# A change to a kernel

A Trainium2 kernel in Tile. Each change is traced through the code before it is run; then its result is given, and at the end why.

## The inputs

The reference program's inputs, by name, type and shape:

~~~text
L0_attn_a_x: float32 [1, 4096, 256]
L0_attn_a_Wq: float32 [256, 256]
L0_attn_a_Wk: float32 [256, 256]
L0_attn_a_Wv: float32 [256, 256]
L0_attn_a_Wo: float32 [256, 256]
L0_attn_a_bo: float32 [256]
L0_attn_a_denom_bias: float32 [1, 16, 1, 1]
L0_attn_b_q_proj_weight: float32 [256, 256]
L0_attn_b_k_proj_weight: float32 [256, 256]
L0_attn_b_v_proj_weight: float32 [256, 256]
L0_attn_b_o_proj_weight: float32 [256, 256]
L0_ffn_phi_w: float32 [2048, 256]
L0_ffn_phi_b: float32 [2048]
L0_ffn_expert_w: float32 [64, 256, 256]
L0_ffn_expert_b: float32 [64, 256]
~~~

## The kernel

This version passes the check below.

~~~python
from collections import deque
from contextlib import ExitStack
import concourse.bass as bass
import concourse.tile as tile
from concourse import mybir
from concourse.bass import ds, ts
from concourse.masks import make_causal_mask, make_identity
from concourse._compat import with_exitstack
F32 = mybir.dt.float32
F32R = mybir.dt.float32r
BF16 = mybir.dt.bfloat16
AF = mybir.ActivationFunctionType
ALU = mybir.AluOpType
AX = mybir.AxisListType
PSUM = bass.MemoryType.PSUM
DRAM = bass.MemoryType.DRAM
P = 128
S = 4096
D = 256
NT = S // P
QB = 512
NQB = S // QB
H = 16
HD = 16
HG = 4
NG = H // HG
E = 2048
NEXP = 64
SLOT = 32
NEC = E // P
EPS = 1e-5
NEG = -1e30
def _bc(ap, shape):
    return ap.to_broadcast(shape)
class _Net:
    def __init__(self, tc, x, ident, identb, maskb, maskbT, eps):
        self.tc, self.nc = tc, tc.nc
        self.x, self.ident, self.eps = x, ident, eps
        self.identb, self.maskb, self.maskbT = identb, maskb, maskbT
    def stats(self, sp, wp):
        nc = self.nc
        mv = sp.tile([P, NT, 2], F32, name="mv")
        for t in range(NT):
            st = wp.tile([P, 6], F32, name="st")
            nc.vector.bn_stats(st, self.x[:, t, :])
            nc.vector.bn_aggr(mv[:, t, :], st)
        rstd = sp.tile([P, NT], F32, name="rstd")
        nc.scalar.activation(rstd, mv[:, :, 1], AF.Sqrt, bias=self.eps)
        nc.vector.reciprocal(rstd, rstd)
        return mv, rstd
    def layer_norm(self, xnT, xn):
        tc, nc = self.tc, self.nc
        with ExitStack() as ctx:
            sp = ctx.enter_context(tc.tile_pool(name="ln_s", bufs=1))
            wp = ctx.enter_context(tc.tile_pool(name="ln_w", bufs=4))
            pp = ctx.enter_context(tc.tile_pool(name="ln_p", bufs=4, space=PSUM))
            mv, rstd = self.stats(sp, wp)
            for t2 in range(NT // 2):
                y = xn[:, 2 * t2 : 2 * t2 + 2, :]
                pt = pp.tile([P, 2, 2, P], F32, name="pt")
                for i in range(2):
                    t = 2 * t2 + i
                    nc.vector.tensor_scalar(
                        y[:, i, :], self.x[:, t, :], mv[:, t, 0:1], rstd[:, t : t + 1],
                        ALU.subtract, ALU.mult,
                    )
                    for c in range(2):
                        nc.tensor.transpose(pt[:, c, i, :], y[:, i, ts(c, P)], self.ident)
                nc.scalar.copy(
                    xnT[:, :, ts(t2, 2 * P)], pt.rearrange("p c i t -> p c (i t)")
                )
    def attention(self, wqT, wkT, wvT, woT, bo=None, db=None):
        tc, nc, x = self.tc, self.nc, self.x
        ident = self.ident
        with ExitStack() as ctx:
            cp = ctx.enter_context(tc.tile_pool(name="at_c", bufs=1))
            dp = ctx.enter_context(tc.tile_pool(name="at_d", bufs=1, space=DRAM))
            wq = cp.tile([P, 2, D], F32, name="wq")
            wk = cp.tile([P, 2, D], F32, name="wk")
            wv = cp.tile([P, 2, D], F32, name="wv")
            wo = cp.tile([P, 2, D], F32, name="wo")
            for t, w in ((wq, wqT), (wk, wkT), (wv, wvT), (wo, woT)):
                nc.sync.dma_start(t, w.rearrange("(c p) o -> p c o", p=P))
            nc.gpsimd.tensor_scalar_mul(wq, wq, 0.25)
            nrs = []
            for n in range(2):
                nr = cp.tile([P, 4, 2, 64], F32, name=f"nr{n}")
                nc.gpsimd.memset(nr, 0.0)
                nrs.append(nr)
            ones = []
            for p in range(2):
                f = cp.tile([P, P], F32, name=f"onef{p}")
                nc.gpsimd.memset(f, 0.0)
                for h2 in range(2):
                    for l in range(2):
                        nc.gpsimd.affine_select(
                            out=f, in_=f, compare_op=ALU.not_equal, fill=1.0,
                            base=-(64 * h2 + 2 * l + p), pattern=[[0, P]], channel_multiplier=1,
                        )
                o = cp.tile([P, P], F32R, name=f"one{p}")
                nc.vector.tensor_copy(o, f)
                ones.append(o)
            if db is not None:
                edb = cp.tile([P, NG], F32, name="edb")
                dbv = db.rearrange("(g j) -> j g", j=HG)
                for j in range(HG):
                    nc.sync.dma_start(edb[ts(j, 32), :], dbv[j].unsqueeze(0).to_broadcast([32, NG]))
                nc.scalar.activation(edb, edb, AF.Exp)
            if bo is not None:
                bot = cp.tile([P, D], F32, name="bot")
                nc.sync.dma_start(bot, bo.rearrange("(o d) -> o d", o=1).partition_broadcast(P))
            VW = HD + 1
            va = cp.tile([P, NT, H * VW + 16], F32, name="va")
            nc.gpsimd.memset(va[:, :, H * VW :], 0.0)
            vah = va[:, :, 0 : H * VW].rearrange("p t (h e) -> p t h e", e=VW)
            nc.gpsimd.memset(vah[:, :, :, HD : HD + 1], 1.0)
            sp1 = ctx.enter_context(tc.tile_pool(name="at_s1", bufs=1))
            wp = ctx.enter_context(tc.tile_pool(name="at_w", bufs=2))
            yp = ctx.enter_context(tc.tile_pool(name="at_y", bufs=4))
            mv, rstd = self.stats(sp1, yp)
            kp = ctx.enter_context(tc.tile_pool(name="at_k", bufs=10))
            qp = ctx.enter_context(tc.tile_pool(name="at_q", bufs=3))
            qmp = ctx.enter_context(tc.tile_pool(name="at_qm", bufs=2))
            prp = ctx.enter_context(tc.tile_pool(name="at_pr", bufs=5))
            sp = ctx.enter_context(tc.tile_pool(name="at_s", bufs=3))
            psc = ctx.enter_context(tc.tile_pool(name="at_psc", bufs=3, space=PSUM))
            pso = ctx.enter_context(tc.tile_pool(name="at_pso", bufs=1, space=PSUM))
            psm = ctx.enter_context(tc.tile_pool(name="at_psm", bufs=1, space=PSUM))
            kd, qd, ad = {}, {}, {}
            ks, qs, qms = {}, {}, {}
            units = [(g, b) for g in range(NG) for b in range(NQB)]
            def prelim(b):
                xb = wp.tile([P, 2, QB], F32, name="xb")
                kd[b] = dp.tile([H, 2, HD, QB], F32R, name=f"kd{b}")
                qd[b] = dp.tile([H, 2, HD, QB], F32R, name=f"qd{b}")
                def norm(t2):
                    ps = psm.tile([P, 2, 2, P], F32, name="psm")
                    for i in range(2):
                        t = 4 * b + 2 * t2 + i
                        y = yp.tile([P, D], F32, name="y")
                        nc.gpsimd.tensor_scalar(
                            y, x[:, t, :], mv[:, t, 0:1], rstd[:, t : t + 1],
                            ALU.subtract, ALU.mult,
                        )
                        for c in range(2):
                            nc.tensor.transpose(ps[:, c, i, :], y[:, ts(c, P)], ident)
                        if bo is not None:
                            nc.gpsimd.tensor_tensor(x[:, t, :], x[:, t, :], bot, ALU.add)
                    nc.scalar.copy(
                        xb[:, :, ts(t2, 2 * P)], ps.rearrange("p c i t -> p c (i t)")
                    )
                def split(w, cc, dst):
                    ps = psm.tile([P, QB], F32, name="psm")
                    for c in range(2):
                        nc.tensor.matmul(
                            ps, w[:, c, ts(cc, P)], xb[:, c, :], start=c == 0, stop=c == 1
                        )
                    hi = wp.tile([P, QB], F32R, name="hi")
                    lo = wp.tile([P, QB], F32R, name="lo")
                    nc.scalar.copy(hi, ps)
                    nc.vector.tensor_tensor(lo, ps, hi.bitcast(F32), ALU.subtract)
                    for l, part in enumerate((hi, lo)):
                        nc.sync.dma_start(
                            dst[ts(cc, 8), l].bitcast(F32), part.bitcast(F32)
                        )
                def values(t2):
                    ps = psm.tile([P, 2, D], F32, name="psm")
                    for i in range(2):
                        for c in range(2):
                            nc.tensor.matmul(
                                ps[:, i, :], xb[:, c, ts(2 * t2 + i, P)], wv[:, c, :],
                                start=c == 0, stop=c == 1,
                            )
                    for i in range(2):
                        nc.scalar.copy(
                            vah[:, 4 * b + 2 * t2 + i, :, 0:HD],
                            ps[:, i, :].rearrange("p (h e) -> p h e", e=HD),
                        )
                out = [lambda t2=t2: norm(t2) for t2 in range(2)]
                out += [lambda cc=cc: split(wk, cc, kd[b]) for cc in range(2)]
                out += [lambda cc=cc: split(wq, cc, qd[b]) for cc in range(2)]
                out += [lambda t2=t2: values(t2) for t2 in range(2)]
                return out
            def load(u):
                g, b = units[u]
                k = kp.tile([P, 2, QB], F32R, name="k")
                q = qp.tile([P, 2, QB], F32R, name="q")
                for p in range(2):
                    for h2 in range(2):
                        h = HG * g + 2 * p + h2
                        nc.sync.dma_start(
                            k[ts(h2, 64), p, :].bitcast(F32),
                            kd[b][h].bitcast(F32).rearrange("l e t -> (l e) t")
                            .unsqueeze(0).to_broadcast([2, 32, QB]),
                        )
                        for l in range(2):
                            nc.sync.dma_start(
                                q[ds(64 * h2 + 32 * l, 32), p, :].bitcast(F32),
                                qd[b][h, l].bitcast(F32).unsqueeze(0)
                                .to_broadcast([2, HD, QB]),
                            )
                ks[u], qs[u] = k, q
            def steps_a(u):
                g, b = units[u]
                q = qs[u]
                mx = sp.tile([P, 4, HG, NQB], F32, name="mx")
                for i in range(4):
                    for kb in range(b + 1):
                        last = kb == b
                        w = (i + 1) * P if last else QB
                        k = ks[u - b + kb]
                        for p in range(2):
                            sc = psc.tile([P, 2, QB], F32, name="sc")
                            for h2 in range(2):
                                hs = ts(h2, 64)
                                nc.tensor.matmul(
                                    sc[:, h2, 0:w], q[hs, p, ts(i, P)], k[hs, p, 0:w],
                                    start=True, stop=not last,
                                )
                            if last:
                                for h2 in range(2):
                                    nc.tensor.matmul(
                                        sc[:, h2, ts(i, P)], self.identb, self.maskb,
                                        start=False, stop=True,
                                    )
                            nc.vector.tensor_reduce(
                                mx[:, i, ts(p, 2), kb : kb + 1], sc[:, :, 0:w], AX.X, ALU.max
                            )
                            yield
                ng = sp.tile([P, 4, HG], F32, name="ng")
                nc.vector.tensor_reduce(
                    ng, mx[:, :, :, 0 : b + 1], AX.X, ALU.max, negate=True
                )
                nr = nrs[u % 2]
                for p in range(2):
                    nc.vector.tensor_copy(nr[:, :, :, p].bitcast(F32R), ng[:, :, ts(p, 2)])
                    nc.vector.tensor_tensor(
                        nr[:, :, :, 2 + p], ng[:, :, ts(p, 2)], nr[:, :, :, p], ALU.subtract
                    )
                ps = psm.tile([P, QB], F32, name="psm")
                for i in range(4):
                    nc.tensor.transpose(
                        ps[:, ts(i, P)],
                        nr[:, i].rearrange("p h c -> p (h c)"),
                        ident,
                    )
                qm = qmp.tile([P, QB], F32R, name="qm")
                nc.scalar.copy(qm, ps)
                qms[u] = qm
            def steps_b(u, side):
                g, b = units[u]
                q, qm = qs[u], qms.pop(u)
                o = pso.tile([P, QB], F32, name="o")
                nk = 4 * (b + 1)
                waiting = deque()
                def weigh():
                    kt, off, pbs = waiting.popleft()
                    for j in range(HG):
                        nc.tensor.matmul(
                            o[ds(32 * j, 32), off:QB], va[:, kt, ds((HG * g + j) * VW, 32)],
                            pbs[j // 2][:, j % 2, off:QB],
                            start=kt == 0, stop=kt == nk - 1,
                        )
                for kt in range(nk):
                    diag = kt >= 4 * b
                    off = (kt - 4 * b) * P if diag else 0
                    k = ks[u - b + kt // 4]
                    pbs = []
                    for p in range(2):
                        sc = psc.tile([P, 2, QB], F32, name="sc")
                        for h2 in range(2):
                            hs = ts(h2, 64)
                            nc.tensor.matmul(
                                sc[:, h2, off:QB], k[hs, p, ts(kt % 4, P)], q[hs, p, off:QB],
                                start=True, stop=False,
                            )
                        for h2 in range(2):
                            hs = ts(h2, 64)
                            nc.tensor.matmul(
                                sc[:, h2, off:QB], ones[p][hs, :], qm[hs, off:QB],
                                start=False, stop=not diag,
                            )
                        if diag:
                            for h2 in range(2):
                                nc.tensor.matmul(
                                    sc[:, h2, ds(off, P)], self.identb, self.maskbT,
                                    start=False, stop=True,
                                )
                        pb = prp.tile([P, 2, QB], F32, name="pb")
                        nc.scalar.activation(pb[:, :, off:QB], sc[:, :, off:QB], AF.Exp)
                        pbs.append(pb)
                        if p == 1:
                            waiting.append((kt, off, pbs))
                            if len(waiting) > 1:
                                weigh()
                        yield
                while waiting:
                    weigh()
                ot = wp.tile([P, QB], F32, name="ot")
                nc.scalar.copy(ot, o)
                side.extend(epilogue(u, ot))
            def epilogue(u, ot):
                g, b = units[u]
                if g == 0:
                    ad[b] = dp.tile([2 * P, QB], F32, name=f"ad{b}")
                d16 = sp.tile([P, 16], F32, name="d16")
                dd = dp.tile([P, 16], F32, name="dd", bufs=2)
                rb = wp.tile([P, QB], F32, name="rb")
                nc.sync.dma_start(
                    d16, ot[HD:P:32, :].rearrange("j (c s) -> j c s", s=16)
                )
                def invert():
                    if db is not None:
                        nc.vector.tensor_scalar(d16, d16, edb[:, g : g + 1], None, ALU.add)
                    nc.vector.reciprocal(d16, d16)
                    nc.sync.dma_start(dd, d16)
                    nc.sync.dma_start(
                        rb,
                        dd.rearrange("(j c) s -> j (c s)", j=HG).unsqueeze(1)
                        .to_broadcast([HG, 32, QB]),
                    )
                def divide():
                    on = wp.tile([P, QB], F32, name="on")
                    nc.gpsimd.tensor_tensor(on, ot, rb, ALU.mult)
                    for j in range(HG):
                        nc.sync.dma_start(
                            ad[b][ds((HG * g + j) * HD, HD), :], on[ds(32 * j, HD), :]
                        )
                back = {}
                def fetch():
                    ao = wp.tile([P, 2, QB], F32, name="ao")
                    nc.sync.dma_start(ao, ad[b].rearrange("(c p) t -> p c t", p=P))
                    back[0] = ao
                def project(i2):
                    ps = psm.tile([P, 2, D], F32, name="psm")
                    for i in range(2):
                        for c in range(2):
                            nc.tensor.matmul(
                                ps[:, i, :], back[0][:, c, ts(2 * i2 + i, P)], wo[:, c, :],
                                start=c == 0, stop=c == 1,
                            )
                    xs = x[:, ds(4 * b + 2 * i2, 2), :]
                    nc.vector.tensor_tensor(xs, ps, xs, ALU.add)
                idle = lambda: None
                out = [idle, invert, idle, idle, divide]
                if g == NG - 1:
                    out += [fetch, idle, idle, lambda: project(0), lambda: project(1)]
                return out
            side = deque()
            def drain():
                while side:
                    side.popleft()()
            for b in range(2):
                for f in prelim(b):
                    f()
                load(b)
            for _ in steps_a(0):
                pass
            for u, (g, b) in enumerate(units):
                if g == 0 and b + 2 < NQB:
                    side.extend(prelim(b + 2))
                    side.append(lambda u=u: load(u + 2))
                elif u + 2 < len(units):
                    load(u + 2)
                if u + 1 < len(units):
                    sa, na = steps_a(u + 1), 8 * (units[u + 1][1] + 1)
                else:
                    sa, na = iter(()), 0
                nb = 8 * (b + 1)
                sb = steps_b(u, side)
                done_a = 0
                for n in range(nb):
                    while done_a < min(na, -(-na * (n + 1) // (nb - 2))):
                        next(sa)
                        done_a += 1
                    if done_a == na:
                        for _ in sa:
                            pass
                    next(sb)
                    if n % 2 and side:
                        side.popleft()()
                for _ in sa:
                    pass
                for _ in sb:
                    pass
                if u + 2 < len(units):
                    while u + 2 not in qs:
                        side.popleft()()
            drain()
    def experts(self, phiT, phi_b, ew, eb, out=None):
        tc, nc, x = self.tc, self.nc, self.x
        with ExitStack() as ctx:
            cp = ctx.enter_context(tc.tile_pool(name="ff_c", bufs=1))
            phi = cp.tile([P, 2, E], F32, name="phi")
            for c in range(2):
                nc.sync.dma_start(phi[:, c, :], phiT[ts(c, P), :])
            phb = cp.tile([P, E], F32, name="phb")
            nc.sync.dma_start(phb, phi_b.rearrange("(o e) -> o e", o=1).partition_broadcast(P))
            xnT = cp.tile([P, 2, S], F32, name="xnT")
            ys = cp.tile([P, NEC, D], F32, name="ys")
            mean = cp.tile([P, P], F32, name="mean")
            nc.gpsimd.memset(mean, 1.0 / D)
            with ExitStack() as c2:
                mp = c2.enter_context(tc.tile_pool(name="ff_m", bufs=1))
                ewp = c2.enter_context(tc.tile_pool(name="ff_ew", bufs=2))
                xt = mp.tile([P, 2, E], F32, name="xt")
                with tc.tile_pool(name="ff_xn", bufs=1) as xp:
                    xn = xp.tile([P, NT, D], F32, name="xn")
                    self.layer_norm(xnT, xn)
                    self._dispatch(phi, phb, xnT, xn, xt)
                self._expert_products(xt, mean, ew, eb, ewp, ys)
            self._combine(phi, phb, xnT, ys, out)
    def _dispatch(self, phi, phb, xnT, xn, xt):
        tc, nc = self.tc, self.nc
        EH = E // 2
        NH = NEXP // 2
        with ExitStack() as ctx:
            wp = ctx.enter_context(tc.tile_pool(name="fd_w", bufs=3))
            sp = ctx.enter_context(tc.tile_pool(name="fd_s", bufs=3))
            pl = ctx.enter_context(tc.tile_pool(name="fd_l", bufs=2, space=PSUM))
            pa = ctx.enter_context(tc.tile_pool(name="fd_a", bufs=1, space=PSUM))
            def logits(h, t):
                lg = pl.tile([P, EH], F32, name="lg")
                for c in range(2):
                    for n in range(2):
                        nc.tensor.matmul(
                            lg[:, ts(n, 512)], xnT[:, c, ts(t, P)],
                            phi[:, c, ds(h * EH + n * 512, 512)], start=c == 0, stop=c == 1,
                        )
                l = wp.tile([P, NH, SLOT], F32, name="l")
                lf = l.rearrange("p n s -> p (n s)")
                nc.vector.tensor_tensor(lf, lg, phb[:, ts(h, EH)], ALU.add)
                m = sp.tile([P, NH], F32, name="m")
                nc.vector.tensor_reduce(m, l, AX.X, ALU.max)
                nc.gpsimd.tensor_tensor(
                    l, l, _bc(m.unsqueeze(2), [P, NH, SLOT]), ALU.subtract
                )
                nc.scalar.activation(lf, lf, AF.Exp)
                s = sp.tile([P, NH], F32, name="s")
                nc.vector.tensor_reduce(s, l, AX.X, ALU.add)
                nc.vector.reciprocal(s, s)
                nc.gpsimd.tensor_tensor(l, l, _bc(s.unsqueeze(2), [P, NH, SLOT]), ALU.mult)
                return lf
            for h in range(2):
                acc = [
                    [pa.tile([P, 512], F32, name=f"acc{d}{n}") for n in range(2)] for d in range(2)
                ]
                nxt = logits(h, 0)
                for t in range(NT):
                    lf = nxt
                    if t + 1 < NT:
                        nxt = logits(h, t + 1)
                    for d in range(2):
                        for n in range(2):
                            nc.tensor.matmul(
                                acc[d][n], xn[:, t, ts(d, P)], lf[:, ts(n, 512)],
                                start=t == 0, stop=t == NT - 1,
                            )
                for d in range(2):
                    for n in range(2):
                        nc.vector.tensor_scalar(
                            xt[:, d, ds(h * EH + n * 512, 512)], acc[d][n],
                            -33000.0, 65000.0, ALU.max, ALU.min,
                        )
    def _expert_products(self, xt, mean, ew, eb, ewp, ys):
        tc, nc = self.tc, self.nc
        with ExitStack() as ctx:
            ep = ctx.enter_context(tc.tile_pool(name="fe_c", bufs=1))
            wp = ctx.enter_context(tc.tile_pool(name="fe_w", bufs=2))
            rp = ctx.enter_context(tc.tile_pool(name="fe_r", bufs=4))
            pp = ctx.enter_context(tc.tile_pool(name="fe_p", bufs=2, space=PSUM))
            py = ctx.enter_context(tc.tile_pool(name="fe_y", bufs=2, space=PSUM))
            ebt = ep.tile([P, NEC, D], F32, name="ebt")
            for j in range(4):
                nc.sync.dma_start(
                    ebt[ds(32 * j, 32), :, :],
                    eb.rearrange("(o c j) h -> j o c h", o=1, j=4)[j].partition_broadcast(32),
                )
            rs = []
            for n in range(4):
                xs = xt[:, :, ts(n, 512)]
                mu = pp.tile([P, 512], F32, name="mu")
                for d in range(2):
                    nc.tensor.matmul(mu, mean, xs[:, d, :], start=d == 0, stop=d == 1)
                sq = wp.tile([P, 2, 512], F32, name="sq")
                for d in range(2):
                    nc.vector.tensor_tensor(xs[:, d, :], xs[:, d, :], mu, ALU.subtract)
                    nc.gpsimd.tensor_tensor(sq[:, d, :], xs[:, d, :], xs[:, d, :], ALU.mult)
                var = pp.tile([P, 512], F32, name="var")
                for d in range(2):
                    nc.tensor.matmul(var, mean, sq[:, d, :], start=d == 0, stop=d == 1)
                r = rp.tile([P, 512], F32, name="r")
                nc.scalar.activation(r, var, AF.Sqrt, bias=self.eps)
                rs.append(r)
            for n in range(4):
                xs = xt[:, :, ts(n, 512)]
                nc.vector.reciprocal(rs[n], rs[n])
                for d in range(2):
                    nc.vector.tensor_tensor(xs[:, d, :], xs[:, d, :], rs[n], ALU.mult)
                nc.scalar.activation(xs, xs, AF.Tanh)
            for ec in range(NEC):
                w = ewp.tile([P, 4, 2, D], F32, name="w")
                nc.sync.dma_start(w, ew[ts(ec, 4)].rearrange("n (c p) h -> p n c h", p=P))
                y = py.tile([P, D], F32, name="y")
                for j in range(4):
                    for c in range(2):
                        nc.tensor.matmul(
                            y[ds(32 * j, 32), :], xt[:, c, ds(ec * P + 32 * j, 32)], w[:, j, c, :],
                            start=c == 0, stop=c == 1,
                        )
                nc.vector.tensor_tensor(ys[:, ec, :], y, ebt[:, ec, :], ALU.add)
    def _combine(self, phi, phb, xnT, ys, out):
        tc, nc, x = self.tc, self.nc, self.x
        with ExitStack() as ctx:
            wp = ctx.enter_context(tc.tile_pool(name="fc_w", bufs=3))
            sp = ctx.enter_context(tc.tile_pool(name="fc_s", bufs=3))
            tp = ctx.enter_context(tc.tile_pool(name="fc_t", bufs=2))
            pl = ctx.enter_context(tc.tile_pool(name="fc_l", bufs=2, space=PSUM))
            pt = ctx.enter_context(tc.tile_pool(name="fc_p", bufs=2, space=PSUM))
            po = ctx.enter_context(tc.tile_pool(name="fc_o", bufs=2, space=PSUM))
            def weights(t):
                l = wp.tile([P, E], F32, name="l")
                for h in range(2):
                    lg = pl.tile([P, E // 2], F32, name="lg")
                    for c in range(2):
                        for n in range(2):
                            nc.tensor.matmul(
                                lg[:, ts(n, 512)], xnT[:, c, ts(t, P)],
                                phi[:, c, ds(h * (E // 2) + n * 512, 512)],
                                start=c == 0, stop=c == 1,
                            )
                    cs = ts(h, E // 2)
                    nc.vector.tensor_tensor(l[:, cs], lg, phb[:, cs], ALU.add)
                ln = l.rearrange("p (n s) -> p n s", s=SLOT)
                by_slot = l.rearrange("p (n s) -> p s n", s=SLOT)
                m = sp.tile([P, SLOT], F32, name="m")
                nc.vector.tensor_reduce(m, by_slot, AX.X, ALU.max)
                nc.gpsimd.tensor_tensor(
                    ln, ln, _bc(m.unsqueeze(1), [P, NEXP, SLOT]), ALU.subtract
                )
                nc.scalar.activation(l, l, AF.Exp)
                s = sp.tile([P, SLOT], F32, name="s")
                nc.vector.tensor_reduce(s, by_slot, AX.X, ALU.add)
                nc.vector.reciprocal(s, s)
                nc.gpsimd.tensor_tensor(ln, ln, _bc(s.unsqueeze(1), [P, NEXP, SLOT]), ALU.mult)
                return l
            nxt = weights(0)
            for t in range(NT):
                l = nxt
                if t + 1 < NT:
                    nxt = weights(t + 1)
                lT = tp.tile([P, NEC, P], F32, name="lT")
                for e4 in range(NEC // 4):
                    ps = pt.tile([P, 4, P], F32, name="ps")
                    for i in range(4):
                        nc.tensor.transpose(ps[:, i, :], l[:, ts(4 * e4 + i, P)], self.ident)
                    if e4 % 2:
                        nc.vector.tensor_copy(lT[:, ts(e4, 4), :], ps)
                    else:
                        nc.scalar.copy(lT[:, ts(e4, 4), :], ps)
                o = po.tile([P, D], F32, name="o")
                for ec in range(NEC):
                    nc.tensor.matmul(
                        o, lT[:, ec, :], ys[:, ec, :], start=ec == 0, stop=ec == NEC - 1
                    )
                nc.vector.tensor_tensor(x[:, t, :], o, x[:, t, :], ALU.add)
                if out is not None:
                    nc.sync.dma_start(out[ts(t, P), :], x[:, t, :])
@with_exitstack
def kernel_body(
    ctx: ExitStack,
    tc: tile.TileContext,
    x_in: bass.AP,
    a_wqT: bass.AP,
    a_wkT: bass.AP,
    a_wvT: bass.AP,
    a_woT: bass.AP,
    a_bo: bass.AP,
    a_db: bass.AP,
    b_wqT: bass.AP,
    b_wkT: bass.AP,
    b_wvT: bass.AP,
    b_woT: bass.AP,
    phiT: bass.AP,
    phi_b: bass.AP,
    ew: bass.AP,
    eb: bass.AP,
    out: bass.AP,
):
    nc = tc.nc
    cp = ctx.enter_context(tc.tile_pool(name="const", bufs=1))
    x = cp.tile([P, NT, D], F32, name="x")
    xv = x_in.rearrange("(t p) d -> p t d", p=P)
    for i in range(8):
        nc.sync.dma_start(x[:, ts(i, 4), :], xv[:, ts(i, 4), :])
    ident = cp.tile([P, P], F32, name="ident")
    make_identity(nc, ident)
    identb = cp.tile([P, P], BF16, name="identb")
    nc.vector.tensor_copy(identb, ident)
    maskf = cp.tile([P, P], F32, name="maskf")
    make_causal_mask(nc, maskf, NEG)
    maskb = cp.tile([P, P], BF16, name="maskb")
    nc.vector.tensor_copy(maskb, maskf)
    maskfT = cp.tile([P, P], F32, name="maskfT")
    nc.gpsimd.memset(maskfT, 0.0)
    nc.gpsimd.affine_select(
        out=maskfT, in_=maskfT, compare_op=ALU.is_ge, fill=NEG,
        base=0, pattern=[[1, P]], channel_multiplier=-1,
    )
    maskbT = cp.tile([P, P], BF16, name="maskbT")
    nc.vector.tensor_copy(maskbT, maskfT)
    eps = cp.tile([P, 1], F32, name="eps")
    nc.gpsimd.memset(eps, EPS)
    net = _Net(tc, x, ident, identb, maskb, maskbT, eps)
    net.attention(a_wqT, a_wkT, a_wvT, a_woT, a_bo, a_db)
    net.experts(phiT, phi_b, ew, eb)
    net.attention(b_wqT, b_wkT, b_wvT, b_woT)
    net.experts(phiT, phi_b, ew, eb, out)
_INS = [
    ("L0_attn_a_x", "rows"),
    ("L0_attn_a_Wq", "T"),
    ("L0_attn_a_Wk", "T"),
    ("L0_attn_a_Wv", "T"),
    ("L0_attn_a_Wo", "T"),
    ("L0_attn_a_bo", ""),
    ("L0_attn_a_denom_bias", "flat"),
    ("L0_attn_b_q_proj_weight", "T"),
    ("L0_attn_b_k_proj_weight", "T"),
    ("L0_attn_b_v_proj_weight", "T"),
    ("L0_attn_b_o_proj_weight", "T"),
    ("L0_ffn_phi_w", "T"),
    ("L0_ffn_phi_b", ""),
    ("L0_ffn_expert_w", ""),
    ("L0_ffn_expert_b", ""),
]
def kernel(**inputs):
    import numpy as _np
    import concourse.bacc as _bacc
    import concourse.tile as _tile
    from concourse import mybir as _mybir
    from concourse.bass_utils import run_bass_kernel_spmd as _run
    nc = _bacc.Bacc("TRN2", target_bir_lowering=False, num_devices=1)
    arrays, args = {}, []
    for name, how in _INS:
        a = _np.asarray(inputs[name])
        if how == "T":
            a = a.T
        elif how == "rows":
            a = a.reshape(S, D)
        elif how == "flat":
            a = a.reshape(-1)
        a = _np.ascontiguousarray(a)
        arrays[f"in_{name}_dram"] = a
        args.append(nc.dram_tensor(f"in_{name}_dram", a.shape, _mybir.dt.from_np(a.dtype), kind="ExternalInput").ap())
    args.append(nc.dram_tensor("out_0_dram", (S, D), _mybir.dt.float32, kind="ExternalOutput").ap())
    with _tile.TileContext(nc) as tc:
        kernel_body(tc, *args)
    r = _run(nc, [arrays], core_ids=[0])
    return r.results[0]["out_0_dram"].reshape(1, S, D)
~~~

## The check

Each version is built for the chip and then run in the instruction-level simulator with its race detector on. The run must end, and the outputs must be finite and agree with the reference within bounds. A version can fail by a data race, a semaphore race, a deadlock, NaN or inf, wrong values, a read of memory that it has not written, or a refusal by the build. The simulator fills memory that was never written with NaN and refuses most reads of bytes that still belong to an earlier tile. Tile gives a tile its slot at its first write; tiles of one tag take their slots in the order in which the code first writes them, while other ready work may be reordered; a deadlock over slots is found when the kernel is built. The race detector takes semaphore waits and drains, with what follows from them, as order. Queue order serves between TensorE's matmuls and transposes, except in the row-tile case below; on another engine it does not order a compute instruction's write after an earlier compute instruction's read, whatever the distance. It also counts as data races, when nothing orders them, two engines on one PSUM bank and 32-partition quadrant, reads included; two matmuls from different row tiles of one tiling mode into one bank and quadrant; and two Pool instructions in which different Q7 cores both read or both write the same 16 partitions, the cores being counted from each operand's start partition. A wait on an engine's compute instruction covers its earlier compute instructions. Most reads of SBUF or PSUM bytes last written under another tensor's name are refused, padding included.

## Change 1, to the kernel above

~~~diff
--- before.py
+++ after.py
@@ -72,6 +72,10 @@
     def attention(self, wqT, wkT, wvT, woT, bo=None, db=None):
         tc, nc, x = self.tc, self.nc, self.x
         ident = self.ident
+        def mm(*a, **k):
+            tc.keep_in_program_order(nc.tensor.matmul(*a, **k))
+        def tr(*a):
+            tc.keep_in_program_order(nc.tensor.transpose(*a))
         with ExitStack() as ctx:
             cp = ctx.enter_context(tc.tile_pool(name="at_c", bufs=1))
             dp = ctx.enter_context(tc.tile_pool(name="at_d", bufs=1, space=DRAM))
@@ -79,7 +83,7 @@
             wk = cp.tile([P, 2, D], F32, name="wk")
             wv = cp.tile([P, 2, D], F32, name="wv")
             wo = cp.tile([P, 2, D], F32, name="wo")
-            for t, w in ((wq, wqT), (wk, wkT), (wv, wvT), (wo, woT)):
+            for t, w in ((wk, wkT), (wq, wqT), (wv, wvT), (wo, woT)):
                 nc.sync.dma_start(t, w.rearrange("(c p) o -> p c o", p=P))
             nc.gpsimd.tensor_scalar_mul(wq, wq, 0.25)
             nrs = []
@@ -115,26 +119,28 @@
             vah = va[:, :, 0 : H * VW].rearrange("p t (h e) -> p t h e", e=VW)
             nc.gpsimd.memset(vah[:, :, :, HD : HD + 1], 1.0)
             sp1 = ctx.enter_context(tc.tile_pool(name="at_s1", bufs=1))
+            xp = ctx.enter_context(tc.tile_pool(name="at_x", bufs=1))
             wp = ctx.enter_context(tc.tile_pool(name="at_w", bufs=2))
             yp = ctx.enter_context(tc.tile_pool(name="at_y", bufs=4))
             mv, rstd = self.stats(sp1, yp)
-            kp = ctx.enter_context(tc.tile_pool(name="at_k", bufs=10))
+            kp = ctx.enter_context(tc.tile_pool(name="at_k", bufs=12))
             qp = ctx.enter_context(tc.tile_pool(name="at_q", bufs=3))
             qmp = ctx.enter_context(tc.tile_pool(name="at_qm", bufs=2))
-            prp = ctx.enter_context(tc.tile_pool(name="at_pr", bufs=5))
+            prp = ctx.enter_context(tc.tile_pool(name="at_pr", bufs=6))
             sp = ctx.enter_context(tc.tile_pool(name="at_s", bufs=3))
             psc = ctx.enter_context(tc.tile_pool(name="at_psc", bufs=3, space=PSUM))
             pso = ctx.enter_context(tc.tile_pool(name="at_pso", bufs=1, space=PSUM))
             psm = ctx.enter_context(tc.tile_pool(name="at_psm", bufs=1, space=PSUM))
             kd, qd, ad = {}, {}, {}
             ks, qs, qms = {}, {}, {}
-            units = [(g, b) for g in range(NG) for b in range(NQB)]
+            units = [(g, b) for b in range(NQB) for g in range(NG)]
             def prelim(b):
-                xb = wp.tile([P, 2, QB], F32, name="xb")
-                kd[b] = dp.tile([H, 2, HD, QB], F32R, name=f"kd{b}")
-                qd[b] = dp.tile([H, 2, HD, QB], F32R, name=f"qd{b}")
+                xb = xp.tile([P, 2, QB], F32, name="xb")
+                kd[b] = dp.tile([H, 2, 2, HD, QB], F32R, name=f"kd{b}")
+                qd[b] = dp.tile([H, 2, 2, HD, QB], F32R, name=f"qd{b}")
+                ys, acc = {}, {}
                 def norm(t2):
-                    ps = psm.tile([P, 2, 2, P], F32, name="psm")
+                    ys[t2] = []
                     for i in range(2):
                         t = 4 * b + 2 * t2 + i
                         y = yp.tile([P, D], F32, name="y")
@@ -142,32 +148,36 @@
                             y, x[:, t, :], mv[:, t, 0:1], rstd[:, t : t + 1],
                             ALU.subtract, ALU.mult,
                         )
-                        for c in range(2):
-                            nc.tensor.transpose(ps[:, c, i, :], y[:, ts(c, P)], ident)
                         if bo is not None:
                             nc.gpsimd.tensor_tensor(x[:, t, :], x[:, t, :], bot, ALU.add)
+                        ys[t2].append(y)
+                def turn(t2):
+                    ps = psm.tile([P, 2, 2, P], F32, name="psm")
+                    for i in range(2):
+                        for c in range(2):
+                            tr(ps[:, c, i, :], ys[t2][i][:, ts(c, P)], ident)
                     nc.scalar.copy(
                         xb[:, :, ts(t2, 2 * P)], ps.rearrange("p c i t -> p c (i t)")
                     )
-                def split(w, cc, dst):
-                    ps = psm.tile([P, QB], F32, name="psm")
-                    for c in range(2):
-                        nc.tensor.matmul(
-                            ps, w[:, c, ts(cc, P)], xb[:, c, :], start=c == 0, stop=c == 1
-                        )
+                def split0(w, cc):
+                    acc[0] = psm.tile([P, QB], F32, name="psm")
+                    mm(acc[0], w[:, 0, ts(cc, P)], xb[:, 0, :], start=True, stop=False)
+                def split1(w, cc, dst, key):
+                    ps = acc[0]
+                    mm(ps, w[:, 1, ts(cc, P)], xb[:, 1, :], start=False, stop=True)
                     hi = wp.tile([P, QB], F32R, name="hi")
                     lo = wp.tile([P, QB], F32R, name="lo")
                     nc.scalar.copy(hi, ps)
                     nc.vector.tensor_tensor(lo, ps, hi.bitcast(F32), ALU.subtract)
                     for l, part in enumerate((hi, lo)):
-                        nc.sync.dma_start(
-                            dst[ts(cc, 8), l].bitcast(F32), part.bitcast(F32)
-                        )
+                        for r in range(2):
+                            hs = dst[ts(cc, 8), r, l] if key else dst[ts(cc, 8), l, r]
+                            nc.sync.dma_start(hs.bitcast(F32), part.bitcast(F32))
                 def values(t2):
                     ps = psm.tile([P, 2, D], F32, name="psm")
                     for i in range(2):
                         for c in range(2):
-                            nc.tensor.matmul(
+                            mm(
                                 ps[:, i, :], xb[:, c, ts(2 * t2 + i, P)], wv[:, c, :],
                                 start=c == 0, stop=c == 1,
                             )
@@ -176,50 +186,67 @@
                             vah[:, 4 * b + 2 * t2 + i, :, 0:HD],
                             ps[:, i, :].rearrange("p (h e) -> p h e", e=HD),
                         )
-                out = [lambda t2=t2: norm(t2) for t2 in range(2)]
-                out += [lambda cc=cc: split(wk, cc, kd[b]) for cc in range(2)]
-                out += [lambda cc=cc: split(wq, cc, qd[b]) for cc in range(2)]
-                out += [lambda t2=t2: values(t2) for t2 in range(2)]
+                idle = lambda: None
+                out = [lambda t2=t2: norm(t2) for t2 in range(2)] + [idle, idle]
+                for t2 in range(2):
+                    out += [lambda t2=t2: turn(t2), idle]
+                for w, dst, key in ((wk, kd[b], True), (wq, qd[b], False)):
+                    for cc in range(2):
+                        out += [
+                            lambda w=w, cc=cc: split0(w, cc),
+                            lambda w=w, cc=cc, dst=dst, key=key: split1(w, cc, dst, key),
+                            idle,
+                        ]
+                for t2 in range(2):
+                    out += [lambda t2=t2: values(t2), idle]
                 return out
-            def load(u):
+            def load_q(u):
+                g, b = units[u]
+                q = qp.tile([P, 2, QB], F32R, name="q")
+                nc.sync.dma_start(
+                    q.bitcast(F32),
+                    qd[b][ts(g, HG)].bitcast(F32)
+                    .rearrange("(p h) l r e t -> (h l r e) p t", p=2),
+                )
+                qs[u] = q
+            def load_k(u, kb):
                 g, b = units[u]
                 k = kp.tile([P, 2, QB], F32R, name="k")
-                q = qp.tile([P, 2, QB], F32R, name="q")
-                for p in range(2):
-                    for h2 in range(2):
-                        h = HG * g + 2 * p + h2
-                        nc.sync.dma_start(
-                            k[ts(h2, 64), p, :].bitcast(F32),
-                            kd[b][h].bitcast(F32).rearrange("l e t -> (l e) t")
-                            .unsqueeze(0).to_broadcast([2, 32, QB]),
-                        )
-                        for l in range(2):
-                            nc.sync.dma_start(
-                                q[ds(64 * h2 + 32 * l, 32), p, :].bitcast(F32),
-                                qd[b][h, l].bitcast(F32).unsqueeze(0)
-                                .to_broadcast([2, HD, QB]),
-                            )
-                ks[u], qs[u] = k, q
+                nc.sync.dma_start(
+                    k.bitcast(F32),
+                    kd[kb][ts(g, HG)].bitcast(F32)
+                    .rearrange("(p h) r l e t -> (h r l e) p t", p=2),
+                )
+                ks[u, kb] = k
+            kseq = [(u, kb) for u, (g, b) in enumerate(units) for kb in range(b + 1)]
+            loaded = [0]
+            def load_to(n):
+                while loaded[0] < min(n, len(kseq)):
+                    u, kb = kseq[loaded[0]]
+                    if u not in qs:
+                        load_q(u)
+                    load_k(u, kb)
+                    loaded[0] += 1
             def steps_a(u):
                 g, b = units[u]
-                q = qs[u]
                 mx = sp.tile([P, 4, HG, NQB], F32, name="mx")
-                for i in range(4):
-                    for kb in range(b + 1):
-                        last = kb == b
+                for kb in range(b + 1):
+                    load_to(kseq.index((u, kb)) + 3)
+                    k, q = ks[u, kb], qs[u]
+                    last = kb == b
+                    for i in range(4):
                         w = (i + 1) * P if last else QB
-                        k = ks[u - b + kb]
                         for p in range(2):
                             sc = psc.tile([P, 2, QB], F32, name="sc")
                             for h2 in range(2):
                                 hs = ts(h2, 64)
-                                nc.tensor.matmul(
+                                mm(
                                     sc[:, h2, 0:w], q[hs, p, ts(i, P)], k[hs, p, 0:w],
                                     start=True, stop=not last,
                                 )
                             if last:
                                 for h2 in range(2):
-                                    nc.tensor.matmul(
+                                    mm(
                                         sc[:, h2, ts(i, P)], self.identb, self.maskb,
                                         start=False, stop=True,
                                     )
@@ -237,52 +264,58 @@
                     nc.vector.tensor_tensor(
                         nr[:, :, :, 2 + p], ng[:, :, ts(p, 2)], nr[:, :, :, p], ALU.subtract
                     )
-                ps = psm.tile([P, QB], F32, name="psm")
-                for i in range(4):
-                    nc.tensor.transpose(
-                        ps[:, ts(i, P)],
-                        nr[:, i].rearrange("p h c -> p (h c)"),
-                        ident,
-                    )
-                qm = qmp.tile([P, QB], F32R, name="qm")
-                nc.scalar.copy(qm, ps)
-                qms[u] = qm
-            def steps_b(u, side):
+                def turn():
+                    ps = psm.tile([P, QB], F32, name="psm")
+                    for i in range(4):
+                        tr(ps[:, ts(i, P)], nr[:, i].rearrange("p h c -> p (h c)"), ident)
+                    qm = qmp.tile([P, QB], F32R, name="qm")
+                    nc.scalar.copy(qm, ps)
+                    qms[u] = qm
+                first.extend([lambda: None, turn])
+            def weigh(v):
+                for h in range(2):
+                    lo = max(v["off"], 256 * h)
+                    if lo >= 256 * (h + 1):
+                        continue
+                    for j in range(HG):
+                        mm(
+                            v["o"][ds(32 * j, 32), lo : 256 * (h + 1)],
+                            va[:, v["kt"], ds((HG * v["g"] + j) * VW, 32)],
+                            v["pbs"][j // 2][:, j % 2, lo : 256 * (h + 1)],
+                            start=v["kt"] == 0, stop=v["kt"] == v["nk"] - 1,
+                        )
+                    yield
+                if v["kt"] == v["nk"] - 1:
+                    ot = wp.tile([P, QB], F32, name="ot")
+                    nc.scalar.copy(ot, v["o"])
+                    late.extend(epilogue(v["u"], ot))
+            def steps_b(u):
                 g, b = units[u]
                 q, qm = qs[u], qms.pop(u)
-                o = pso.tile([P, QB], F32, name="o")
+                o = None
                 nk = 4 * (b + 1)
-                waiting = deque()
-                def weigh():
-                    kt, off, pbs = waiting.popleft()
-                    for j in range(HG):
-                        nc.tensor.matmul(
-                            o[ds(32 * j, 32), off:QB], va[:, kt, ds((HG * g + j) * VW, 32)],
-                            pbs[j // 2][:, j % 2, off:QB],
-                            start=kt == 0, stop=kt == nk - 1,
-                        )
                 for kt in range(nk):
                     diag = kt >= 4 * b
                     off = (kt - 4 * b) * P if diag else 0
-                    k = ks[u - b + kt // 4]
+                    k = ks[u, kt // 4]
                     pbs = []
                     for p in range(2):
                         sc = psc.tile([P, 2, QB], F32, name="sc")
                         for h2 in range(2):
                             hs = ts(h2, 64)
-                            nc.tensor.matmul(
+                            mm(
                                 sc[:, h2, off:QB], k[hs, p, ts(kt % 4, P)], q[hs, p, off:QB],
                                 start=True, stop=False,
                             )
                         for h2 in range(2):
                             hs = ts(h2, 64)
-                            nc.tensor.matmul(
+                            mm(
                                 sc[:, h2, off:QB], ones[p][hs, :], qm[hs, off:QB],
                                 start=False, stop=not diag,
                             )
                         if diag:
                             for h2 in range(2):
-                                nc.tensor.matmul(
+                                mm(
                                     sc[:, h2, ds(off, P)], self.identb, self.maskbT,
                                     start=False, stop=True,
                                 )
@@ -290,15 +323,12 @@
                         nc.scalar.activation(pb[:, :, off:QB], sc[:, :, off:QB], AF.Exp)
                         pbs.append(pb)
                         if p == 1:
-                            waiting.append((kt, off, pbs))
-                            if len(waiting) > 1:
-                                weigh()
+                            if o is None:
+                                o = pso.tile([P, QB], F32, name="o")
+                            queue.append(
+                                weigh(dict(u=u, g=g, kt=kt, off=off, o=o, pbs=pbs, nk=nk))
+                            )
                         yield
-                while waiting:
-                    weigh()
-                ot = wp.tile([P, QB], F32, name="ot")
-                nc.scalar.copy(ot, o)
-                side.extend(epilogue(u, ot))
             def epilogue(u, ot):
                 g, b = units[u]
                 if g == 0:
@@ -328,65 +358,75 @@
                         )
                 back = {}
                 def fetch():
-                    ao = wp.tile([P, 2, QB], F32, name="ao")
+                    ao = xp.tile([P, 2, QB], F32, name="ao")
                     nc.sync.dma_start(ao, ad[b].rearrange("(c p) t -> p c t", p=P))
                     back[0] = ao
                 def project(i2):
                     ps = psm.tile([P, 2, D], F32, name="psm")
                     for i in range(2):
                         for c in range(2):
-                            nc.tensor.matmul(
+                            mm(
                                 ps[:, i, :], back[0][:, c, ts(2 * i2 + i, P)], wo[:, c, :],
                                 start=c == 0, stop=c == 1,
                             )
                     xs = x[:, ds(4 * b + 2 * i2, 2), :]
                     nc.vector.tensor_tensor(xs, ps, xs, ALU.add)
                 idle = lambda: None
-                out = [idle, invert, idle, idle, divide]
+                out = [idle] * 5 + [invert] + [idle] * 6 + [divide]
                 if g == NG - 1:
-                    out += [fetch, idle, idle, lambda: project(0), lambda: project(1)]
+                    out += [idle, idle, fetch] + [idle] * 6
+                    out += [lambda: project(0), idle, lambda: project(1)]
                 return out
-            side = deque()
-            def drain():
-                while side:
-                    side.popleft()()
-            for b in range(2):
-                for f in prelim(b):
-                    f()
-                load(b)
+            queue, first, late, side = deque(), deque(), deque(), deque()
+            def values_step(n):
+                while len(queue) > n:
+                    for _ in queue[0]:
+                        return
+                    queue.popleft()
+            def beside():
+                for d in (first, late, side):
+                    if d:
+                        d.popleft()()
+            for f in prelim(0):
+                f()
+            load_to(1)
             for _ in steps_a(0):
                 pass
+            while first:
+                first.popleft()()
+            LEAD = 6
             for u, (g, b) in enumerate(units):
-                if g == 0 and b + 2 < NQB:
-                    side.extend(prelim(b + 2))
-                    side.append(lambda u=u: load(u + 2))
-                elif u + 2 < len(units):
-                    load(u + 2)
+                if g == 0 and b + 1 < NQB:
+                    side.extend(prelim(b + 1))
                 if u + 1 < len(units):
+                    if units[u + 1][0] == 0:
+                        while side:
+                            beside()
                     sa, na = steps_a(u + 1), 8 * (units[u + 1][1] + 1)
                 else:
                     sa, na = iter(()), 0
                 nb = 8 * (b + 1)
-                sb = steps_b(u, side)
+                sb = steps_b(u)
                 done_a = 0
                 for n in range(nb):
-                    while done_a < min(na, -(-na * (n + 1) // (nb - 2))):
+                    next(sb)
+                    while done_a < min(na, -(-na * (n + 1) // max(1, nb - LEAD))):
                         next(sa)
                         done_a += 1
+                        values_step(1)
                     if done_a == na:
                         for _ in sa:
                             pass
-                    next(sb)
-                    if n % 2 and side:
-                        side.popleft()()
+                    values_step(1)
+                    beside()
                 for _ in sa:
                     pass
-                for _ in sb:
-                    pass
-                if u + 2 < len(units):
-                    while u + 2 not in qs:
-                        side.popleft()()
-            drain()
+                while first:
+                    beside()
+            while queue:
+                values_step(0)
+            while late or side:
+                beside()
     def experts(self, phiT, phi_b, ew, eb, out=None):
         tc, nc, x = self.tc, self.nc, self.x
         with ExitStack() as ctx:
~~~

### Trace

1. The diff, in order.
 - `mm`/`tr` wrap TensorE calls in `tc.keep_in_program_order`. The weight loads swap order.
 - Pools: new `at_x` (xb, ao, one slot each); `at_k` goes 10 to 12, `at_pr` 5 to 6. `units` becomes b-major.
 - `kd`/`qd` gain a copy axis. `norm` splits into `norm`/`turn`, and `split` into `split0`/`split1`, both using PSUM tag `psm` (bufs=1).
 - `load` becomes `load_q`/`load_k`/`load_to`, and `steps_a` runs kb outermost.
 - The qm transposes become a deferred `turn` in `first`, also tag `psm`.
 - `weigh` becomes a generator over two 256-column halves of `o`.
 - The epilogue gets more idles and goes to `late`. The driver gains `beside`, which pops `first`, `late` and `side`.

2. SBUF space: is it close enough to the limit to need bytes? Per partition:
 - const: 32768 + 3·512 + 3·256 + 32 = 35104.
 - at_c: weights 8192, nr 4096, onef and one 2048, edb 32, bot 1024, va 36864 = 52256. Running total 87360.
 - at_s1: 384 gives 87744. at_x: 8192 gives 95936. at_w (hi, lo, ot, rb, on, two slots each): 20480 gives 116416. at_y: 4224 gives 120640.
 - at_k: 49152 gives 169792. at_q: 12288 gives 182080. at_qm: 4096 gives 186176. at_pr: 24576 gives 210752. at_s: 1920 gives 212672.
 The usable space is about 208 KiB, so it fits, but narrowly. PSUM is 3·2 + 1 + 1 = 8 banks, exactly full.

3. DRAM layout. For keys, `dst[ts(cc, 8), r, l]` is stored as h, r, l, e, and the load reads `(h r l e)`. Each head fills 64 partitions: hi, lo, hi, lo. For queries, `dst[.., l, r]` is read as `(h l r e)`: hi, hi, lo, lo. The products cover all four pairs, as the old broadcast loads did. All four (r, l) blocks are written by the four DMAs of `split1` before the reads. The shapes agree: `(p h)` with p=2 splits four heads into two pairs, giving [128, 2, 512]. This closes.

4. Key slots. Does `load_to(kseq.index((u, kb)) + 3)` run past `kd`? In the last `kb` of unit (3, b) it would ask for units of b+1. `steps_a` for (0, b+1) starts only after `while side: beside()`, but lookahead of 2 entries can come sooner. For u=3 (g=3, b=0), steps_a(3) runs during u=2 with index 3 and loads up to entry 6, that is kseq[4] = (4, 0) and kseq[5] = (4, 1). At that point `kd[1]` exists as a tile because `prelim(1)` was called at u=0. The loads read `qd[1]` and `kd[1]`, yet `split1` may not yet have been traced. This is examined in the next step.

5. Timing in block b=0. Each unit has nb = 8 and therefore 8 calls of `beside`. `side` is extended at u=0 with 24 items:
 - 0–1 norm, 2–3 idle, 4 turn, 5 idle, 6 turn, 7 idle.
 - wk: 8 split0, 9 split1, 10 idle, 11 split0, 12 split1, 13 idle.
 - wq: 14 split0, 15 split1, 16 idle, 17 split0, 18 split1, 19 idle.
 - values at 20 and 22.
 Each call pops one, so call number equals item number: u=0 takes 0–7, u=1 takes 8–15, u=2 starts at 16. At u=2, n=0, steps_a(3) begins inside `next(sa)` and calls `load_to(6)`, before call 16. Item 18 has not run, so half of `qd[1]` (heads 8–15) is unwritten. `load_q(4)` takes g=0, heads 0–3, whose `split1` is item 15, already traced. Its keys `kd[1]` come from items 9 and 12. Those reads are therefore written. This closes for the first block.

6. Tag `psm` has one slot. Can another `psm` tile be opened between `split0` and `split1`? `split0` writes `acc[0]`; its last accesses are the second matmul, the ScalarE `hi` copy and the VectorE subtract, all in `split1`, one `beside` call later. Within a call the order is `for d in (first, late, side)`, so anything in `first` runs before `split1`.

7. When does `first` hold the qm `turn`? `steps_a` ends with `first.extend([lambda: None, turn])`. With nb=8, LEAD=6 and na=8:
 - n=0: ceil(8·1/2) = 4 a-steps.
 - n=1: ceil(8·2/2) = 8, so `done_a == na`, the generator is exhausted and `first` is filled. `beside` at n=1 pops the idle.
 - n=2: `beside` pops `turn`.
 Over units this gives calls 2, 10 and 18. Call 2 meets norm, call 10 meets idle. Call 18, at u=2, n=2, meets item 18, `split1(wq, 1, …)`, whose `split0` was call 17.

8. The emitted order at call 18 is then: `split0` matmul into psm tile A (call 17), four `tr` into psm tile B (`turn`), then the `split1` matmul into A. B cannot take the single slot until A is released, and A's release depends on all its accessors, `split1`'s matmul and its two readers among them. That matmul went through `mm`, and the four transposes through `tr`; `tc.keep_in_program_order` holds it behind them on TensorE. So the transposes wait for the slot, and the slot waits for a matmul kept behind the transposes. Reordering other ready work cannot free it, because precisely these instructions are pinned. The cycle follows from fixed Python counts, not from a schedule.

9. Other psm users: is `late` a further source? `project` of b=0 comes from `late` during later units and is likewise popped before `side`, so it could also meet a `split1`. One collision is already enough.

10. `weigh` on halves. At kt=0, off=0, each quadrant of `o`'s bank gets a `start=True` matmul on columns 0–255 and then another on 256–511. On PSUM the Trainium skill says such a matmul clears the written bits of the whole 2 KiB bank for its quadrants. The second start therefore clears the bits of columns 0–255, and kt=1 (start=False) overwrites there, dropping the kt=0 term. On a chip that would be finite wrong values.

11. `late` backlog and `ot` (two slots): `divide(u)` needs `ot(u)` and `rb(u)`, neither behind a pinned matmul that waits for `divide(u)`, so no second cycle shows there.

12. Weighing: step 8 is a slot cycle found while the kernel is built, certain in the first attention call. Step 10 is also certain but needs a run to show. The forecast is a deadlock over the one `psm` slot, with step 10's second start behind it.

Verdict before the run: it deadlocks (chance of passing: 3 in 100).

### Result

The version deadlocked.

~~~text
DeadlockException: Deadlock detected!
Tile y_2603 (needed by I-2604, InstTensorScalarPtr from kernel.py::147) is waiting for a slot of tag 'y' (without tag= or offset=, a tile's tag is its name) of pool 'at_y' (bufs=4); all of that tag's slots are held by y_1267, y_1270, y_1299, y_1302.
Tile q_1047 (needed by I-1048, InstDMACopy from kernel.py::206) is waiting for a slot of tag 'q' (without tag= or offset=, a tile's tag is its name) of pool 'at_q' (bufs=3); all of that tag's slots are held by q_381, q_459, q_642.
Tile psm_936 (needed by I-937, InstMatmult from kernel.py::78) is waiting for a slot of tag 'psm' (without tag= or offset=, a tile's tag is its name) of pool 'at_psm' (bufs=1); all of that tag's slots are held by psm_925.
If the tiles on a line above must be live at the same time, raise bufs= for their tag or give some of them another tag.
  line 696, in kernel: with _tile.TileContext(nc) as tc:
~~~

## Trying a fix

Step 8 found it: `psm_936`, first written by I-937, a line 78 transpose of the qm `turn`, waits for `psm_925` of `split0`. The repair tried here keeps `first` and `late` out until `split1`. Step 10's second start is mended too; step 5 missed `steps_a(2)` loading unit 4 before `qd[1]` is written.

~~~diff
--- before.py
+++ after.py
@@ -134,4 +134,5 @@
             kd, qd, ad = {}, {}, {}
             ks, qs, qms = {}, {}, {}
+            acc, ready = {}, set()
             units = [(g, b) for b in range(NQB) for g in range(NG)]
             def prelim(b):
@@ -139,5 +140,5 @@
                 kd[b] = dp.tile([H, 2, 2, HD, QB], F32R, name=f"kd{b}")
                 qd[b] = dp.tile([H, 2, 2, HD, QB], F32R, name=f"qd{b}")
-                ys, acc = {}, {}
+                ys = {}
                 def norm(t2):
                     ys[t2] = []
@@ -164,5 +165,5 @@
                     mm(acc[0], w[:, 0, ts(cc, P)], xb[:, 0, :], start=True, stop=False)
                 def split1(w, cc, dst, key):
-                    ps = acc[0]
+                    ps = acc.pop(0)
                     mm(ps, w[:, 1, ts(cc, P)], xb[:, 1, :], start=False, stop=True)
                     hi = wp.tile([P, QB], F32R, name="hi")
@@ -174,4 +175,6 @@
                             hs = dst[ts(cc, 8), r, l] if key else dst[ts(cc, 8), l, r]
                             nc.sync.dma_start(hs.bitcast(F32), part.bitcast(F32))
+                    if not key and cc == 1:
+                        ready.add(b)
                 def values(t2):
                     ps = psm.tile([P, 2, D], F32, name="psm")
@@ -224,4 +227,6 @@
                 while loaded[0] < min(n, len(kseq)):
                     u, kb = kseq[loaded[0]]
+                    if units[u][1] not in ready:
+                        break
                     if u not in qs:
                         load_q(u)
@@ -283,5 +288,5 @@
                             va[:, v["kt"], ds((HG * v["g"] + j) * VW, 32)],
                             v["pbs"][j // 2][:, j % 2, lo : 256 * (h + 1)],
-                            start=v["kt"] == 0, stop=v["kt"] == v["nk"] - 1,
+                            start=v["kt"] == 0 and h == 0, stop=v["kt"] == v["nk"] - 1,
                         )
                     yield
@@ -385,5 +390,5 @@
                     queue.popleft()
             def beside():
-                for d in (first, late, side):
+                for d in (side,) if acc else (first, late, side):
                     if d:
                         d.popleft()()
~~~

While `acc` is open, `beside` pops only `side`, whose next item is `split1`, so no other `psm` tile intervenes. `ready` holds back unit 4's q, which `load_to(5)` would read at u=1, before item 15; the drain before each new block still guarantees its loads. In `weigh` the second half finds clear bits and overwrites. At most five `pb` tiles are live against six slots. Remaining risks are the few spare SBUF bytes and the out-of-order `ot` releases from the `late` backlog. Chance of passing: 77 in 100.

The patched version passed the check.

The run confirms that the patched version builds, ends and agrees with the reference; it was not run on a chip. The patch cures the fault: `beside` serves only `side` while `acc` is open. In return the qm `turn` and the epilogue items wait a call there, and unit 4's loads move to u=3. The changes to `ready` and `start` were not tested alone, so neither is proven. `late` is a queue and hands out the divides in unit order, so the releases of `ot` are not out of order; the backlog can only code a release after the first write that waits for it.

## Why change 1 failed

The deciding rule is that a one-slot tag admits no second tile until every access to the first is done, so pinned TensorE order must not put another user between its opening and closing matmul. It comes from the code and the message. Before the change `split` issued both matmuls in one call, without `tc.keep_in_program_order`, which protected these lines.

On a chip. The build stops while the instructions are being ordered, so no program exists and nothing reaches a chip.

The trace in hindsight. The forecast was right, and step 8 decided it.

Steps 4 and 5 are false about when `load_q(4)` is coded: "steps_a(3) runs during u=2 with index 3" misses that `steps_a(2)`, in u=1 before call 8, runs `load_to(5)` and so `load_q(4)`, while `qd[1]` is first written by item 15. "Those reads are therefore written" fails, and with it step 3's "before the reads" for that load; the outcome was not run alone. In the patched version `ready` holds that load back.

Step 7's "Call 2 meets norm" is false: item 2 is an idle. Step 9's "it could also meet a `split1`" does not come about for b=0: in the failing version's calls `late` reaches `project(0)` at call 70, and the last `split1` of `prelim(2)` is popped at call 50.

Step 10 is right about the written bits by the Trainium skill's page on PSUM, except that in b=0 kt=1 has `off` 128, so only columns 128–255 lose the term. The patched version starts only the first half at `kt` 0, and the second half finds its bits clear. Step 2's sum recounts, and the message is about slots and names no lack of space.

To carry over. When an accumulation in a one-slot PSUM tag is split over scheduler steps and TensorE order is pinned, count the calls to see whether another user of that tag can be emitted between opening and closing matmul.
